# A change to a kernel

A Trainium2 kernel in raw Bass. Each change is traced through the code before it is run; then its result is given, and at the end why.

## The inputs

The reference program's inputs, by name, type and shape:

~~~text
x: float32 [8, 256, 128]
ctx_1024: float32 [8, 512, 128]
L0_attn_Wq: float32 [128, 128]
L0_attn_bq: float32 [128]
L0_attn_Wk: float32 [128, 128]
L0_attn_bk: float32 [128]
L0_attn_Wv: float32 [128, 128]
L0_attn_bv: float32 [128]
L0_attn_Wo: float32 [128, 128]
L0_attn_bo: float32 [128]
L0_xattn_Wq: float32 [128, 128]
L0_xattn_bq: float32 [128]
L0_xattn_Wk: float32 [128, 128]
L0_xattn_bk: float32 [128]
L0_xattn_Wv: float32 [128, 128]
L0_xattn_bv: float32 [128]
L0_xattn_Wo: float32 [128, 128]
L0_xattn_bo: float32 [128]
L0_ffn_router_w: float32 [8, 128]
L0_ffn_gate_w: float32 [8, 352, 128]
L0_ffn_up_w: float32 [8, 352, 128]
L0_ffn_down_w: float32 [8, 128, 352]
~~~

## The kernel

This version passes the check below. Parts that the changes do not touch are left out, as marked.

~~~python
from contextlib import ExitStack
import concourse.bass as bass
from concourse import mybir
F32 = mybir.dt.float32
F32R = mybir.dt.float32r
I32 = mybir.dt.int32
U32 = mybir.dt.uint32
ALU = mybir.AluOpType
ACT = mybir.ActivationFunctionType
AX = mybir.AxisListType
P = 128
LN_EPS = 1e-5
H, E = 16, 8
G, J = 4, 4
SCALE = 1.0 / float(E) ** 0.5
CEILING = 30.0
CH = 16
END = ("y2", "x2T", "lg")
PROJ = ("q2", "k2", "v2", "nq", "nk")
SELF = ("qk1", "v1", "s1", "p1T", "y1", "x1T")
SLOTS = {0: (("q2", "X"),), 1: (("k2", "Y"),), 2: (("qk1", "X"),), 3: (("v2", "Y"), ("worst", "Y")), 4: (("v1", "X"),),
         5: (("s1", "Y"),), 6: (("y2", "X"),), 7: (("p1T", "Y"),), 8: (("nq", "X"),), 9: (("y1", "Y"),), 10: (("nk", "X"),),
         11: (("x2T", "X"),), 12: (("lg", "X"),), 13: (("x1T", "Y"),)}
ORDER = tuple(s for n in range(CH) for s in SLOTS.get(n, ()))
BANK = dict(ORDER)
LOOP = (2, 6)
def parts(i, B):
    return ((END if 1 <= i <= B else ()) + (PROJ if 0 <= i + 1 < B else ()) + (SELF if 0 <= i + 2 < B else ())
            + (("worst",) if i == B else ()))
def fill_numbers(B):
    at, count = {}, {"X": 0, "Y": 0}
    for i in range(-2, B + 1):
        for step, bank in ORDER:
            if step in parts(i, B):
                count[bank] += 1
                at[step, i] = count[bank]
    return at
def wait_apart(eng, w, sem, count):
    if isinstance(count, int):
        eng.wait_ge(sem, count)
        return
    eng.compute_val(count)
    eng.wait_ge(w["sem"], w["n"])
    eng.wait_ge(sem, count)
def attention(nc, ctx, w, io):
    B, S, D = io["x"].shape
    SC = io["ctxT"].shape[1] // B
    QT, KT = S // P, SC // P
    x_t = io["x"].rearrange("b (t p) d -> b p t d", p=P)
    at = fill_numbers(B)
    lo, hi = LOOP
    def number(step, i, back=0):
        if isinstance(i, int):
            return at[step, i - back]
        first = at[step, lo - back]
        each = at[step, lo + 1] - at[step, lo]
        return first + each * (i - lo)
# ... lines 58 to 61 left out
    def x1T_of(b):
        return w["x1T"][:, bass.ds(b, 1)].rearrange("p b s -> p (b s)")
    def sb(name, shape, dt=F32):
        return ctx.enter_context(nc.sbuf_tensor(name, shape, dt))
    def sem(name):
        return ctx.enter_context(nc.semaphore(name))
# ... lines 68 to 70 left out
    qkT1 = sb("qkT1", [P, 2, S])
    v1 = sb("v1", [P, QT, D])
    negmax1 = sb("negmax1", [P, QT])
    shift1 = sb("shift1", [P, QT])
    p1 = sb("p1", [P, QT, S])
    sum1 = sb("sum1", [P, QT])
    rsum1 = sb("rsum1", [P, QT])
    p1T = sb("p1T", [P, QT, S])
    bv_cols = sb("bv_cols", [P, P])
    wvo = sb("wvo", [P, 2, D])
# ... lines 81 to 97 left out
    oS = sb("oS", [P, G, S])
    oT = sb("oT", [P, 2, S])
    rden = sb("rden", [P, S])
    aT = sb("aT", [P, S])
# ... lines 102 to 106 left out
    x2s = sb("x2s", [P, QT, D])
    x2T = sb("x2T", [P, S])
    half = sb("half", [P, QT])
    qd = nc.dram_tensor("q_parts", [2, P, S], F32).ap()
    kd = nc.dram_tensor("k_parts", [2, P, SC], F32).ap()
    od = nc.dram_tensor("outputs_and_sums", [2 * E, G, J, S], F32).ap()
    psS = ctx.enter_context(nc.psum_tensor("psS", [P, 2, J * S], F32))
    psO = ctx.enter_context(nc.psum_tensor("psO", [P, G, S], F32))
    psX = ctx.enter_context(nc.psum_tensor("psX", [P, 512], F32))
    psY = ctx.enter_context(nc.psum_tensor("psY", [P, 512], F32))
    ps = {"X": psX, "Y": psY}
    filled = {"X": sem("X_filled"), "Y": sem("Y_filled")}
    taken = {"X": sem("X_taken"), "Y": sem("Y_taken")}
    xT_in, xrow_in, ctx_in = sem("xT_in"), sem("xrow_in"), sem("ctx_in")
    xb_ready, rstd1_ready, x1b_ready, rstd2_ready, x2_stored = (
        sem(n) for n in ("xb_ready", "rstd1_ready", "x1b_ready", "rstd2_ready", "x2_stored"))
    negmax_ready, shift_ready, rsum_ready = sem("negmax_ready"), sem("shift_ready"), sem("rsum_ready")
    t1_ready, st1_ready, mv1_ready, ve1_ready, x1_ready = (
# ... lines 125 to 127 left out
    qhigh_ready, khigh_ready, rden_ready = sem("qhigh_ready"), sem("khigh_ready"), sem("rden_ready")
    o_out, att_in, aT_ready = sem("outputs_out"), sem("outputs_in"), sem("aT_ready")
    bv_ready, wvo_done, wvo_ready = sem("bv_cols_ready"), sem("wvo_done"), sem("wvo_ready")
    norms_ready, worst_ready, worst_all_ready = sem("norm_products_ready"), sem("worst_ready"), sem("worst_of_all_ready")
# ... lines 132 to 134 left out
    sq_ready, sk_ready = sem("sq_ready"), sem("sk_ready")
    heads_ready, vaug_cleared = sem("heads_ready"), sem("vaug_cleared")
    kd_in, qd_in, kst_in, qrep_in, qst_ready = (sem(n) for n in ("kd_in", "qd_in", "kst_in", "qrep_in", "qst_ready"))
    scores_done, probs_ready, pv_done, o_taken = (sem(n) for n in ("scores_done", "probs_ready", "pv_done", "o_taken"))
    block = ctx.enter_context(nc.Block())
    def rounds(eng, one):
        for i in range(-2, lo):
            one(i, i % 2, parts(i, B))
        with eng.Fori(0, (hi - lo) // 2) as r:
            for p in range(2):
                one(lo + p + 2 * r, p, parts(lo, B))
        for i in range(hi, B + 1):
            one(i, i % 2, parts(i, B))
    @block.sync
    def _(sp):
        for dst, src in w["first_loads"]:
            sp.dma_start(dst, src).then_inc(w["first_in"], 16)
        load_x = lambda b: sp.dma_start(xTb[:], io["xT"][:, bass.ds(b * S, S)]).then_inc(xT_in, 16)
        load_rows = lambda b: sp.dma_start(xrow[:], x_t[bass.ds(b, 1)].rearrange("b p t d -> p (b t) d")).then_inc(xrow_in, 16)
        load_ctx = lambda b: sp.dma_start(ctxb[:], io["ctxT"][:, bass.ds(b * SC, SC)]).then_inc(ctx_in, 16)
        load_x(0)
        load_rows(0)
        load_ctx(0)
        def one(i, p, steps):
            if "qk1" in steps and (not isinstance(i, int) or i > -2):
                sp.wait_ge(filled[BANK["v1"]], number("v1", i, 1))
                load_x(i + 2)
                sp.wait_ge(xb_ready, i + 2)
                load_rows(i + 2)
            if "y2" in steps:
                sp.wait_ge(o_taken, 2 * i)
                if not isinstance(i, int) or i > 1:
                    sp.wait_ge(att_in, 16 * (i - 1))
                for j in range(J):
                    sp.dma_start(od[:, :, j], oS[32 * j:32 * j + 2 * E]).then_inc(o_out, 16)
            if isinstance(i, int) and i == 0:
                sp.wait_ge(w["empty_ready"], 3)
                for dst, src in w["background"]:
                    sp.dma_start(dst, src).then_inc(w["background_in"], 16)
            if "k2" in steps:
                q = 1 - p
                for n in (number("k2", i), number("q2", i), 64 * (i + 1), 16 * (i + 2), CH * i, 64 * i, i - 1, number("v2", i)):
                    sp.compute_val(n)
                if not isinstance(i, int) or i >= 0:
                    sp.wait_ge(kst_in, 64 * (i + 1))
                    sp.wait_ge(qrep_in, 64 * (i + 1))
                sp.wait_ge(taken["X"], number("q2", i))
                sp.dma_start(qd.rearrange("c p s -> p c s"), qsplit[:].bitcast(F32)).then_inc(qd_in, 16)
                sp.wait_ge(taken["Y"], number("k2", i))
                sp.dma_start(kd.rearrange("c p s -> p c s"), ksplit[:].bitcast(F32)).then_inc(kd_in, 16)
                sp.wait_ge(qd_in, 16 * (i + 2))
                if not isinstance(i, int) or i >= 0:
                    sp.wait_ge(qst_ready, i + 1)
                for c in range(4):
                    sp.dma_start(qrep[32 * c:32 * c + 32],
                                 qd[c // 2].rearrange("(g r) s -> r g s", g=G)).then_inc(qrep_in, 16)
            if "y2" in steps:
                sp.wait_ge(o_out, 64 * i)
                if not isinstance(i, int) or i > 1:
                    sp.wait_ge(aT_ready, i - 1)
                sp.dma_start(oT[:], od.rearrange("(n e) g j s -> (e g j) n s", n=2)).then_inc(att_in, 16)
            if "k2" in steps:
                sp.wait_ge(kd_in, 16 * (i + 2))
                if not isinstance(i, int) or i >= 1:
                    sp.wait_ge(scores_done, CH * i)
                for c in range(4):
                    sp.dma_start(kst[32 * c:32 * c + 32, q].bitcast(F32),
                                 kd[c % 2].rearrange("(g r) s -> r g s", g=G)).then_inc(kst_in, 16)
                if not isinstance(i, int) or i + 2 < B:
                    sp.wait_ge(filled["Y"], number("v2", i))
                    load_ctx(i + 2)
        rounds(sp, one)
    @block.tensor
    def _(pe):
        def mm(out_, l, r, start=True, stop=True, **k):
            return nc.tensor.matmul(out_, l, r, start=start, stop=stop, **k)
        def step(name, i, p):
            bank = ps[BANK[name]]
            fill = number(name, i)
            if not isinstance(fill, int) or fill > 1:
                pe.wait_ge(taken[BANK[name]], fill - 1)
            if name == "qk1":
                pe.wait_ge(xT_in, 16 * (i + 3))
                mm(bank[:, 0:S], w["wq1"], xTb[:])
                last = mm(bank[:, S:2 * S], w["wk1"], xTb[:])
            elif name == "v1":
                if isinstance(i, int) and i == -2:
                    pe.wait_ge(w["sem"], w["n"])
                    mm(psO[:, 0, 0:D], w["wv1T"], w["wo1"])
# ... lines 224 to 226 left out
                for n in range(QT):
                    last = mm(bank[:, n * D:(n + 1) * D], xTb[:, n * P:(n + 1) * P], wvo[:, 0])
            elif name == "s1":
                pe.wait_ge(taken[BANK["qk1"]], number("qk1", i))
                for n in range(QT):
                    last = mm(bank[:, n * S:(n + 1) * S], qkT1[:, 0, n * P:(n + 1) * P], qkT1[:, 1, :])
            elif name == "p1T":
                for kt in range(QT):
                    for n in range(QT):
                        last = nc.tensor.transpose(bank[:, kt * S + n * P:kt * S + (n + 1) * P],
                                                   p1[:, n, kt * P:(kt + 1) * P], w["ident"])
            elif name == "y1":
                pe.wait_ge(taken[BANK["v1"]], number("v1", i))
                for n in range(QT):
                    for kt in range(QT):
                        last = mm(bank[:, n * D:(n + 1) * D], p1T[:, kt, n * P:(n + 1) * P], v1[:, kt, :], start=kt == 0, stop=kt == QT - 1)
            elif name == "x1T":
                pe.wait_ge(x1_ready, i + 3)
                for n in range(QT):
                    last = nc.tensor.transpose(bank[:, n * P:(n + 1) * P], x1[:, n, :], w["ident"])
            elif name == "q2":
                pe.wait_ge(taken[BANK["x1T"]], number("x1T", i, 1))
                last = mm(bank[:, 0:S], w["wq2"][:], x1T_of(i + 1))
            elif name == "k2":
                pe.wait_ge(ctx_in, 16 * (i + 2))
                last = mm(bank[:], w["wk2"][:], ctxb[:])
            elif name == "v2":
                for n in range(KT):
                    last = mm(bank[:, n * D:(n + 1) * D], ctxb[:, n * P:(n + 1) * P], w["wv2"][:])
            elif name == "nq":
                if isinstance(i, int) and i == -1:
                    pe.wait_ge(heads_ready, 1)
                pe.wait_ge(sq_ready, i + 2)
                last = mm(bank[:, 0:S], w["heads"][:], sq[:])
            elif name == "nk":
                pe.wait_ge(sk_ready, i + 2)
                last = mm(bank[:], w["heads"][:], sk[:])
            elif name == "y2":
                pe.wait_ge(aT_ready, i)
                for n in range(QT):
                    last = mm(bank[:, n * D:(n + 1) * D], aT[:, n * P:(n + 1) * P], w["wo2"][:])
            elif name == "x2T":
                pe.wait_ge(x2_ready, i)
                for n in range(QT):
# ... lines 271 to 274 left out
            else:
                pe.wait_ge(taken["X"], number("x2T", i))
                for n in range(QT):
                    last = mm(bank[:, 8 * n:8 * n + 8], x2T[:, n * P:(n + 1) * P], w["router"][:])
            last.then_inc(filled[BANK[name]], 1)
        def scores(i, p, c):
            g, kt = c // KT, c % KT
            if c == 0:
                pe.wait_ge(kst_in, 64 * (i + 1))
                pe.wait_ge(qst_ready, i + 1)
            if c >= 2 or not isinstance(i, int) or i > 0:
                pe.wait_ge(probs_ready, CH * i + c - 1)
            for jj in range(J // 2):
                last = mm(psS[:, c % 2, jj * 2 * S:(jj + 1) * 2 * S], kst[:, p, g, kt * P:(kt + 1) * P],
                          qst[:, p, g, 2 * jj:2 * jj + 2, :])
            last.then_inc(scores_done, 1)
        def times_v(i, p, c):
            g, kt = c // KT, c % KT
            if c % 8 == 0 and (not isinstance(i, int) or i > 0):
                pe.wait_ge(o_taken, 2 * i - 1 + c // 8)
            pe.wait_ge(probs_ready, CH * i + c + 1)
            for j in range(J):
                last = mm(psO[32 * j:32 * j + 32, g, :], vaug[:, p, kt, G * g + j, :], p2[:, c % NP2, j * S:(j + 1) * S],
                          start=kt == 0, stop=kt == KT - 1, tile_position=(0, 32 * j), skip_group_check=True)
            last.then_inc(pv_done, 1)
        def one(i, p, steps):
            cross = not isinstance(i, int) or 0 <= i < B
            for c in range(CH):
                if cross and c + 1 < CH:
                    scores(i, p, c + 1)
                if cross and c == CH - 1 and "k2" in steps:
                    scores(i + 1, 1 - p, 0)
                for name, _ in SLOTS.get(c, ()):
                    if name in steps:
                        step(name, i, p)
                if cross:
                    times_v(i, p, c)
            if isinstance(i, int) and i == -1:
                pe.wait_ge(vaug_cleared, 2)
                scores(0, 0, 0)
# ... lines 315 to 317 left out
    def _(act):
        def one(i, p, steps):
            cross = not isinstance(i, int) or 0 <= i < B
            for c in range(CH):
                if cross:
                    act.wait_ge(scores_done, CH * i + c + 1)
                    if c >= NP2 or not isinstance(i, int) or i > 0:
                        act.wait_ge(pv_done, CH * i + c + 1 - NP2)
                    nc.scalar.activation(p2[:, c % NP2, :], psS[:, c % 2, :], ACT.Exp, scale=SCALE,
                                         bias=-CEILING).then_inc(probs_ready, 1)
                if c == 3 and "qk1" in steps:
                    bank = ps[BANK["qk1"]]
                    act.wait_ge(filled[BANK["qk1"]], number("qk1", i))
                    nc.scalar.activation(qkT1[:, 0, :], bank[:, 0:S], ACT.Identity, bias=w["bcol"][:, 0:1])
                    nc.scalar.activation(qkT1[:, 1, :], bank[:, S:2 * S], ACT.Identity,
                                         bias=w["bcol"][:, 1:2]).then_inc(taken[BANK["qk1"]], 1)
                    if isinstance(i, int) and i == -2:
                        act.wait_ge(wvo_done, 1)
                        nc.scalar.activation(wvo[:].rearrange("p n d -> p (n d)"), psO[:, 0, 0:2 * D], ACT.Identity).then_inc(wvo_ready, 1)
                if c == 6 and "s1" in steps:
                    act.wait_ge(shift_ready, i + 3)
                    for n in range(QT):
                        last = nc.scalar.activation(p1[:, n, :], psY[:, n * S:(n + 1) * S], ACT.Exp, scale=SCALE,
                                                    bias=shift1[:, n:n + 1], accum_out=sum1[:, n:n + 1])
                    last.then_inc(taken["Y"], 1)
# ... lines 343 to 347 left out
    def _(dve):
        V = nc.vector
        def read(name, i):
            dve.wait_ge(filled[BANK[name]], number(name, i))
            return ps[BANK[name]]
        def took(name, ins):
            ins.then_inc(taken[BANK[name]], 1)
        def split(name, i, dst, n, bias, high_ready):
            bank = read(name, i)
            V.tensor_scalar(dst[:, 0, :], bank[:, 0:n], bias, None, ALU.add).then_inc(high_ready, 1)
            dve.wait_ge(high_ready, i + 2)
            took(name, V.scalar_tensor_tensor(dst[:, 1, :], bank[:, 0:n], bias, dst[:, 0, :].bitcast(F32),
                                              ALU.add, ALU.subtract))
        def statistics(src, src_ready, st, st_ready, mv, mv_ready, ve, ve_ready, count):
            dve.wait_ge(src_ready, count)
            for n in range(QT):
                last = V.bn_stats(st[:, n, :], src[:, n, :])
            last.then_inc(st_ready, 1)
            wait_apart(dve, w, st_ready, count)
            for n in range(QT):
                last = V.bn_aggr(mv[:, n, :], st[:, n, :])
            last.then_inc(mv_ready, 1)
            dve.wait_ge(mv_ready, count)
            V.tensor_scalar(ve[:], mv[:, :, 1], LN_EPS, None, ALU.add).then_inc(ve_ready, 1)
        def outputs(half, count):
            dve.wait_ge(pv_done, count)
            V.tensor_copy(oS[:, 2 * half:2 * half + 2], psO[:, 2 * half:2 * half + 2]).then_inc(o_taken, 1)
        def step(name, i, p):
# ... lines 376 to 395 left out
            elif name == "y2":
# ... lines 397 to 401 left out
                statistics(t2, t2_ready, st2, st2_ready, mv2, mv2_ready, ve2, ve2_ready, i)
            elif name == "s1":
                bank = read(name, i)
                V.tensor_reduce(negmax1[:], bank[:].rearrange("p (t k) -> p t k", t=QT), AX.X, ALU.max,
                                negate=True).then_inc(negmax_ready, 1)
                dve.wait_ge(negmax_ready, i + 3)
                V.tensor_scalar(shift1[:], negmax1[:], SCALE, None, ALU.mult).then_inc(shift_ready, 1)
            elif name == "nq":
                took(name, V.tensor_reduce(w["qnorm"][:, bass.ds(i + 1, 1)], read(name, i)[:, 0:S], AX.X, ALU.max))
            elif name == "nk":
                took(name, V.tensor_reduce(w["knorm"][:, bass.ds(i + 1, 1)], read(name, i)[:], AX.X, ALU.max))
            elif name == "p1T":
                bank = read(name, i)
                V.reciprocal(rsum1[:], sum1[:]).then_inc(rsum_ready, 1)
                took(name, V.tensor_copy(p1T[:].rearrange("p t d -> p (t d)"), bank[:]))
            elif name == "x2T":
                took(name, V.tensor_copy(x2T[:], read(name, i)[:, 0:S]))
            elif name == "y1":
                bank = read(name, i)
                dve.wait_ge(xb_ready, i + 3)
                dve.wait_ge(rsum_ready, i + 3)
                for n in range(QT):
# ... lines 424 to 426 left out
                dve.wait_ge(t1_ready, i + 3)
                dve.sem_inc(taken[BANK[name]], 1)
                statistics(t1, t1_ready, st1, st1_ready, mv1, mv1_ready, ve1, ve1_ready, i + 3)
            elif name == "worst":
                bank = read(name, i)
                V.tensor_reduce(worst_all[:], bank[0:1, 0:P], AX.X, ALU.max).then_inc(worst_all_ready, 1)
                dve.wait_ge(worst_all_ready, 1)
                dve.sem_inc(taken[BANK[name]], 1)
                V.tensor_scalar(w["unbounded"][:], worst_all[:], 0.98 * (CEILING / SCALE) ** 2, 0.0,
                                ALU.is_le, ALU.is_equal).then_inc(w["decided"], 1)
            elif name == "lg":
                took(name, V.tensor_copy(w["logits"][:, bass.ds(QT * (i - 1), QT), :],
                                         read(name, i)[:, 0:8 * QT].rearrange("p (t e) -> p t e", t=QT)))
            elif name == "x1T":
                dve.wait_ge(rstd1_ready, i + 3)
                if not isinstance(i, int) or i > -2:
                    dve.wait_ge(x1b_ready, i + 2)
                for n in range(QT):
# ... lines 445 to 447 left out
        def x1b_of(b):
            return w["x1b"][:, bass.ds(b, 1)].rearrange("p b t d -> p (b t) d")
        def one(i, p, steps):
            cross = not isinstance(i, int) or 0 <= i < B
            if not isinstance(i, int) or i >= 1:
                outputs(1, CH * i)
            if isinstance(i, int) and i == B:
                V.tensor_tensor(prod[:], w["qnorm"][:], w["knorm"][:], ALU.mult).then_inc(norms_ready, 1)
                dve.wait_ge(norms_ready, 1)
                V.tensor_reduce(worst[:], prod[:], AX.X, ALU.max).then_inc(worst_ready, 1)
            for c in range(CH):
                for name, _ in SLOTS.get(c, ()):
                    if name in steps and name != "qk1":
                        step(name, i, p)
                if c == 5 and "y2" in steps:
                    dve.wait_ge(att_in, 16 * i)
                    V.reciprocal(rden[:], oT[:, 1]).then_inc(rden_ready, 1)
                    dve.wait_ge(rden_ready, i)
                    V.tensor_tensor(aT[:], oT[:, 0], rden[:], ALU.mult).then_inc(aT_ready, 1)
                if c == 8 and "y2" in steps:
                    dve.wait_ge(rstd2_ready, i)
                    if not isinstance(i, int) or i >= 2:
                        dve.wait_ge(x2_stored, i - 1)
                    for n in range(QT):
                        last = V.tensor_scalar(x2s[:, n, :], t2[:, n, :], mv2[:, n, 0:1], rstd2[:, n:n + 1], ALU.subtract, ALU.mult)
                    last.then_inc(x2_ready, 1)
                if c == 9 and cross:
                    if not isinstance(i, int) or i >= 1:
                        dve.wait_ge(o_out, 64 * i)
                    outputs(0, CH * i + 8)
        dve.wait_ge(w["sem"], w["n"])
        dve.wait_ge(w["first_in"], 16 * len(w["first_loads"]))
        V.tensor_scalar(bv_cols[:], w["route_consts"]["ones"], w["bcol"][:, 4:5], None, ALU.mult).then_inc(bv_ready, 1)
        V.tensor_copy(w["heads"][:], w["same_head"]).then_inc(heads_ready, 1)
        rounds(dve, one)
    @block.gpsimd
    def _(pool):
        Q = nc.gpsimd
        def one(i, p, steps):
            if "qk1" in steps:
                pool.wait_ge(xrow_in, 16 * (i + 3))
                if not isinstance(i, int) or i > -2:
                    pool.wait_ge(t1_ready, i + 2)
                Q.tensor_tensor(xb[:], xrow[:], w["bo1"][:].unsqueeze(1).broadcast_to([P, QT, D]), ALU.add).then_inc(xb_ready, 1)
            if "k2" in steps:
                if not isinstance(i, int) or i >= 0:
                    pool.wait_ge(filled["X"], number("nk", i, 1))
                pool.wait_ge(khigh_ready, i + 2)
                Q.tensor_tensor(sk[:], ksplit[:, 0, :].bitcast(F32), ksplit[:, 0, :].bitcast(F32), ALU.mult).then_inc(sk_ready, 1)
                pool.wait_ge(qhigh_ready, i + 2)
                Q.tensor_tensor(sq[:], qsplit[:, 0, :].bitcast(F32), qsplit[:, 0, :].bitcast(F32), ALU.mult).then_inc(sq_ready, 1)
            if "y2" in steps:
                pool.wait_ge(ve2_ready, i)
                Q.tensor_tensor(rstd2[:], ve2[:], half[:], ALU.pow).then_inc(rstd2_ready, 1)
            if "k2" in steps:
                pool.wait_ge(qrep_in, 64 * (i + 2))
                if not isinstance(i, int) or i >= 1:
                    wait_apart(pool, w, scores_done, CH * i)
                for j in range(J):
                    last = Q.tensor_scalar(qst[:, 1 - p, :, j, :], qrep[:], w["place"][:, j:j + 1], 1.0, ALU.mult, ALU.mult)
                last.then_inc(qst_ready, 1)
            if "y2" in steps:
                pool.wait_ge(x2_ready, i)
                Q.tensor_copy(w["x2"][:, bass.ds(QT * (i - 1), QT), 0:D], x2s[:]).then_inc(x2_stored, 1)
            if "qk1" in steps:
                pool.wait_ge(ve1_ready, i + 3)
                Q.tensor_tensor(rstd1[:], ve1[:], half[:], ALU.pow).then_inc(rstd1_ready, 1)
                pool.wait_ge(x1_ready, i + 3)
                Q.tensor_tensor(x1b_of(i + 2), x1[:], w["bo2"][:].unsqueeze(1).broadcast_to([P, QT, D]), ALU.add).then_inc(x1b_ready, 1)
        def x1b_of(b):
            return w["x1b"][:, bass.ds(b, 1)].rearrange("p b t d -> p (b t) d")
# ... lines 519 to 523 left out
        Q.iota(w["x2"][:, :, D:D + 4].bitcast(I32), [[P, B * QT], [0, 4]], base=0, channel_multiplier=1).then_inc(w["empty_ready"], 1)
        pool.wait_ge(w["sem"], w["n"])
        rounds(pool, one)
        pool.wait_ge(x2_stored, B)
def exact_attention(nc, ctx, w, io):
    B, S, D = io["x"].shape
    SC = io["ctxT"].shape[1] // B
    QT, KT = S // P, SC // P
    CHUNKS, MAXIMA = G * KT, H * QT
    def sb(name, shape, dt=F32):
        return ctx.enter_context(nc.sbuf_tensor(name, shape, dt))
    def sem(name):
        return ctx.enter_context(nc.semaphore("e_" + name))
# ... lines 537 to 554 left out
    x2s = sb("e_x2s", [P, QT, D])
    x2T = sb("e_x2T", [P, S])
    half = sb("e_half", [P, QT])
    qd = nc.dram_tensor("e_q_parts", [2, P, S], F32).ap()
    kd = nc.dram_tensor("e_k_parts", [2, P, SC], F32).ap()
    md = nc.dram_tensor("e_m_parts", [H, 2, S], F32).ap()
    psS = ctx.enter_context(nc.psum_tensor("e_psS", [P, 2, J * S], F32))
    psO = ctx.enter_context(nc.psum_tensor("e_psO", [P, G, S], F32))
    psX = ctx.enter_context(nc.psum_tensor("e_psX", [P, 512], F32))
    psY = ctx.enter_context(nc.psum_tensor("e_psY", [P, 512], F32))
    cleared, vaug_cleared, start = sem("cleared"), sem("vaug_cleared"), sem("batch_may_start")
    names = ("q2", "k2", "v2", "mT", "T0", "T1", "aT", "y2", "x2T", "lg")
    done = {n: sem(n + "_done") for n in names}
    took = {n: sem(n + "_taken") for n in names}
# ... lines 569 to 574 left out
    CLEARED = 5
    def for_batches(eng, one, prepare=lambda: None):
        eng.wait_ge(w["decided"], 1)
        flag = eng.value_load(w["unbounded"][0:1, 0:1], min_val=0, max_val=1)
        with eng.If(flag > 0):
            prepare()
            with eng.Fori(0, B) as b:
                eng.wait_ge(start, b + CLEARED)
                one(b)
    block = ctx.enter_context(nc.Block())
    @block.sync
    def _(sp):
        def one(b):
            sp.dma_start(ctxb[:], io["ctxT"][:, bass.ds(b * SC, SC)]).then_inc(ctx_in, 16)
            sp.wait_ge(took["k2"], b + 1)
            sp.dma_start(kd.rearrange("c p s -> p c s"), ksplit[:].bitcast(F32)).then_inc(kd_in, 16)
            sp.wait_ge(took["q2"], b + 1)
            sp.dma_start(qd.rearrange("c p s -> p c s"), qsplit[:].bitcast(F32)).then_inc(qd_in, 16)
            sp.wait_ge(kd_in, 16 * (b + 1))
            for c, part in enumerate((0, 1, 0)):
                sp.dma_start(kst[32 * c:32 * c + 32].bitcast(F32), kd[part].rearrange("(g r) s -> r g s", g=G)).then_inc(kst_in, 16)
            sp.wait_ge(qd_in, 16 * (b + 1))
            for c, part in enumerate((0, 0, 1)):
                for j in range(J):
                    r = 32 * c + E * j
                    sp.dma_start(qst[r:r + E, :, j, :].bitcast(F32),
                                 qd[part].rearrange("(g r) s -> r g s", g=G)[E * j:E * j + E]).then_inc(qst_in, 16)
            sp.wait_ge(took["mT"], b + 1)
            sp.dma_start(md, msplit[:].bitcast(F32)).then_inc(md_in, 16)
            sp.wait_ge(md_in, 16 * (b + 1))
            for j in range(J):
                r = 96 + E * j
                sp.dma_start(qst[r:r + 2, :, j, :].bitcast(F32),
                             md[G * j:G * j + G].rearrange("g r s -> r g s")).then_inc(mst_in, 16)
        for_batches(sp, one)
    @block.tensor
    def _(pe):
        def mm(out_, l, r, start_=True, stop=True, **k):
            return nc.tensor.matmul(out_, l, r, start=start_, stop=stop, **k)
        def one(b):
            x1T_b = w["x1T"][:, bass.ds(b, 1)].rearrange("p b s -> p (b s)")
            pe.wait_ge(ctx_in, 16 * (b + 1))
            mm(psY[:], w["wk2"][:], ctxb[:]).then_inc(done["k2"], 1)
            mm(psX[:, 0:S], w["wq2"][:], x1T_b).then_inc(done["q2"], 1)
            pe.wait_ge(took["q2"], b + 1)
            for t in range(KT):
                last = mm(psX[:, t * D:(t + 1) * D], ctxb[:, t * P:(t + 1) * P], w["wv2"][:])
            last.then_inc(done["v2"], 1)
            pe.wait_ge(took["k2"], b + 1)
            pe.wait_ge(took["v2"], b + 1)
            pe.wait_ge(kst_in, 48 * (b + 1))
            pe.wait_ge(qst_in, 192 * (b + 1))
            for n in range(MAXIMA):
                g, j, t = n // (J * QT), n // QT % J, n % QT
                if n >= 2:
                    pe.wait_ge(max_taken, MAXIMA * b + n - 1)
                mm((psY, psX)[n % 2][:], qst[0:96, g, j, t * P:(t + 1) * P], kst[0:96, g, :]).then_inc(max_done, 1)
            pe.wait_ge(max_taken, MAXIMA * (b + 1))
            for t in range(QT):
                last = nc.tensor.transpose(psY[0:H, t * P:(t + 1) * P], m2[:, t].rearrange("p j g -> p (j g)"), w["ident"])
            last.then_inc(done["mT"], 1)
            pe.wait_ge(mst_in, 64 * (b + 1))
            for c in range(CHUNKS):
                g, kt = c // KT, c % KT
                if c >= 2:
                    pe.wait_ge(probs_ready, CHUNKS * b + c - 1)
                for jj in range(J // 2):
                    last = mm(psS[:, c % 2, jj * 2 * S:(jj + 1) * 2 * S], kst[:, g, kt * P:(kt + 1) * P], qst[:, g, 2 * jj:2 * jj + 2, :])
                last.then_inc(scores_done, 1)
                pe.wait_ge(probs_ready, CHUNKS * b + c + 1)
                for j in range(J):
                    last = mm(psO[32 * j:32 * j + 32, g, :], vaug[:, kt, G * g + j, :], p2[:, c % 2, j * S:(j + 1) * S],
                              start_=kt == 0, stop=kt == KT - 1, tile_position=(0, 32 * j), skip_group_check=True)
                last.then_inc(pv_done, 1)
            pe.wait_ge(o_taken, b + 1)
            for n, (name, bank) in enumerate((("T0", psX), ("T1", psY))):
                for g in range(G):
                    last = nc.tensor.transpose(bank[:, g * P:(g + 1) * P], oS[:, g, n * P:(n + 1) * P], w["ident"])
                last.then_inc(done[name], 1)
            pe.wait_ge(took["T1"], b + 1)
            for n in range(QT):
                last = nc.tensor.transpose(psX[:, n * P:(n + 1) * P], att[:, n].rearrange("p e h -> p (e h)"), w["ident"])
            last.then_inc(done["aT"], 1)
            pe.wait_ge(took["aT"], b + 1)
            for n in range(QT):
                last = mm(psY[:, n * D:(n + 1) * D], aT[:, n * P:(n + 1) * P], w["wo2"][:])
            last.then_inc(done["y2"], 1)
            pe.wait_ge(x2_ready, b + 1)
            for n in range(QT):
                last = nc.tensor.transpose(psX[:, n * P:(n + 1) * P], x2s[:, n, :], w["ident"])
            last.then_inc(done["x2T"], 1)
            pe.wait_ge(took["x2T"], b + 1)
            for n in range(QT):
                last = mm(psY[:, 8 * n:8 * n + 8], x2T[:, n * P:(n + 1) * P], w["router"][:])
            last.then_inc(done["lg"], 1)
        for_batches(pe, one)
    @block.scalar
    def _(act):
        def one(b):
            for c in range(CHUNKS):
                if c >= 2:
                    act.wait_ge(pv_done, CHUNKS * b + c - 1)
                act.wait_ge(scores_done, CHUNKS * b + c + 1)
                nc.scalar.activation(p2[:, c % 2, :], psS[:, c % 2, :], ACT.Exp, scale=SCALE).then_inc(probs_ready, 1)
        for_batches(act, one)
    @block.vector
    def _(dve):
        V = nc.vector
        def prepare():
            V.memset(kst[96:128].rearrange("p g s -> p (g s)").bitcast(F32), 1.0).then_inc(start, 1)
            V.memset(qst[:].rearrange("p g j s -> p (g j s)").bitcast(F32), 0.0).then_inc(start, 1)
        LINKS = 10
        def one(b):
            links = [0]
            def link(ins):
                links[0] += 1
                ins.then_inc(step_done, 1)
                wait_apart(dve, w, step_done, LINKS * b + links[0])
            def read(name, bank):
                dve.wait_ge(done[name], b + 1)
                return bank
            def split(name, dst, bank, n, bias):
                read(name, bank)
                link(V.tensor_scalar(dst[:, 0, :], bank[:, 0:n], bias, None, ALU.add))
                V.scalar_tensor_tensor(dst[:, 1, :], bank[:, 0:n], bias, dst[:, 0, :].bitcast(F32),
                                       ALU.add, ALU.subtract).then_inc(took[name], 1)
            split("k2", ksplit, psY, SC, w["bcol"][:, 3:4])
            split("q2", qsplit, psX, S, w["bcol"][:, 2:3])
            V.tensor_tensor(vaug[:, :, :, 0:E], read("v2", psX)[:].rearrange("p (t h e) -> p t h e", t=KT, h=H),
                            w["bv2"][:].rearrange("p (h e) -> p h e", h=H).unsqueeze(1).broadcast_to([P, KT, H, E]),
                            ALU.add).then_inc(took["v2"], 1)
            for n in range(MAXIMA):
                g, j, t = n // (J * QT), n // QT % J, n % QT
                dve.wait_ge(max_done, MAXIMA * b + n + 1)
                V.tensor_reduce(m2[:, t, j, g:g + 1], (psY, psX)[n % 2][:], AX.X, ALU.max).then_inc(max_taken, 1)
            read("mT", psY)
            link(V.tensor_scalar(msplit[:, 0, :], psY[0:H, 0:S], -1.0, None, ALU.mult))
            V.scalar_tensor_tensor(msplit[:, 1, :], psY[0:H, 0:S], -1.0, msplit[:, 0, :].bitcast(F32),
                                   ALU.mult, ALU.subtract).then_inc(took["mT"], 1)
            dve.wait_ge(pv_done, CHUNKS * (b + 1))
            V.tensor_copy(oS[:], psO[:]).then_inc(o_taken, 1)
            for n, (name, bank) in enumerate((("T0", psX), ("T1", psY))):
                T = read(name, bank)[:].rearrange("p (h c) -> p h c", c=32)
                link(V.reciprocal(rden[:, n, :], T[:, :, E]))
                V.tensor_tensor(att[:, n].rearrange("p e h -> p h e"), T[:, :, 0:E], rden[:, n, :].unsqueeze(2).broadcast_to([P, H, E]),
                                ALU.mult).then_inc(took[name], 1)
            V.tensor_copy(aT[:], read("aT", psX)[:, 0:S]).then_inc(took["aT"], 1)
            link(V.tensor_tensor(t2[:], read("y2", psY)[:, 0:QT * D].rearrange("p (t d) -> p t d", t=QT),
                                 w["x1b"][:, bass.ds(b, 1)].rearrange("p b t d -> p (b t) d"), ALU.add))
            for n in range(QT):
                last = V.bn_stats(st2[:, n, :], t2[:, n, :])
            link(last)
            for n in range(QT):
                last = V.bn_aggr(mv2[:, n, :], st2[:, n, :])
            link(last)
            V.tensor_scalar(ve2[:], mv2[:, :, 1], LN_EPS, None, ALU.add).then_inc(ve2_ready, 1)
            dve.wait_ge(rstd2_ready, b + 1)
            for n in range(QT):
                last = V.tensor_scalar(x2s[:, n, :], t2[:, n, :], mv2[:, n, 0:1], rstd2[:, n:n + 1], ALU.subtract, ALU.mult)
            last.then_inc(x2_ready, 1)
            dve.wait_ge(x2_ready, b + 1)
            link(V.tensor_copy(w["x2"][:, bass.ds(QT * b, QT), 0:D], x2s[:]))
            V.tensor_copy(x2T[:], read("x2T", psX)[:, 0:S]).then_inc(took["x2T"], 1)
            link(V.tensor_copy(w["logits"][:, bass.ds(QT * b, QT), :],
                               read("lg", psY)[:, 0:8 * QT].rearrange("p (t e) -> p t e", t=QT)))
            assert links[0] == LINKS
            dve.sem_inc(start, 1)
        for_batches(dve, one, prepare)
    @block.gpsimd
    def _(pool):
        Q = nc.gpsimd
        def prepare():
            Q.memset(vaug[:, :, :, E:32], 0.0).then_inc(vaug_cleared, 1)
            pool.wait_ge(vaug_cleared, 1)
            Q.memset(vaug[:, :, :, E:E + 1], 1.0).then_inc(start, 1)
            Q.memset(half[:], -0.5).then_inc(start, 2)
        def one(b):
            pool.wait_ge(ve2_ready, b + 1)
            Q.tensor_tensor(rstd2[:], ve2[:], half[:], ALU.pow).then_inc(rstd2_ready, 1)
        for_batches(pool, one, prepare)
def experts(nc, ctx, w, io):
    out = io["out"].rearrange("b s d -> (b s) d")
    NTOK, D = out.shape
    NT, NE, F = NTOK // P, w["logits"].shape[2], w["gu"].shape[2] // 2
    NS = w["slots"].shape[0] // P
    FC = w["down"].shape[2]
    tail = F - (FC - 1) * P
    def sb(name, shape, dt=F32):
        return ctx.enter_context(nc.sbuf_tensor(name, shape, dt))
    def sem(name):
        return ctx.enter_context(nc.semaphore(name))
# ... lines 766 to 772 left out
    before = sb("before", [P, NE, NT])
# ... lines 774 to 785 left out
    LEAD = 6
# ... lines 787 to 800 left out
    psX = ctx.enter_context(nc.psum_tensor("psXs", [P, 512], F32))
    psG = ctx.enter_context(nc.psum_tensor("psG", [P, 2, 512], F32))
    psU = ctx.enter_context(nc.psum_tensor("psU", [P, 2, 512], F32))
    psH = ctx.enter_context(nc.psum_tensor("psH", [P, 512], F32))
    psY = ctx.enter_context(nc.psum_tensor("psYs", [P, 2, 512], F32))
# ... lines 806 to 818 left out
    def pipeline(eng, one):
        loops = (NS - 1 - LEAD) // 2
        for s in range(LEAD):
            one(s, s % 2, s // 2)
        with eng.Fori(0, loops) as r:
            for p in range(2):
                one(LEAD + p + 2 * r, p, LEAD // 2 + r)
        for s in range(LEAD + 2 * loops, NS + 3):
            one(s, s % 2, s // 2)
    def inside(s, back):
        return not isinstance(s, int) or 0 <= s - back < NS
    def of(tiles, s):
        return tiles[:, bass.ds(s, 1)].rearrange("p s c -> p (s c)")
    @block.vector
    def _(dve):
        V = nc.vector
        steps = [0]
        def link(ins):
            steps[0] += 1
            ins.then_inc(routed, 1)
            dve.wait_ge(routed, steps[0])
        def by_expert(a):
            return a.unsqueeze(1).broadcast_to([P, NT, NE])
# ... lines 842 to 867 left out
        def one(s, p, h):
            if inside(s, 0):
                dve.wait_ge(silu_ready, s + 1)
                if inside(s, 2):
                    dve.wait_ge(hT_done, s - 1)
                V.tensor_tensor(hid[:, p, 0:F], silu[:, p, :], psU[:, p, 0:F], ALU.mult).then_inc(hid_ready, 1)
            if inside(s, 3):
                dve.wait_ge(rstd3_ready, s - 2)
                if inside(s, 5):
                    dve.wait_ge(stored[1 - p], 16 * (h - 2 + p))
                V.tensor_scalar(y3[:, 1 - p], t3[:, 1 - p], mv3[:, 1 - p, 0:1], rstd3[:, 1 - p:2 - p],
                                ALU.subtract, ALU.mult).then_inc(y3_ready, 1)
            if inside(s, 2):
                dve.wait_ge(y_done, s - 1)
                if isinstance(s, int) and s == 2:
                    dve.wait_ge(xs_in, 16)
                V.tensor_tensor(t3[:, p], psY[:, p, 0:D], of(xs, s - 2)[:, 0:D], ALU.add).then_inc(t3_ready, 1)
                dve.wait_ge(t3_ready, s - 1)
                V.bn_stats(st3[:, p], t3[:, p]).then_inc(st3_ready, 1)
                wait_apart(dve, w, st3_ready, s - 1)
                V.bn_aggr(mv3[:, p], st3[:, p]).then_inc(mv3_ready, 1)
                dve.wait_ge(mv3_ready, s - 1)
                V.tensor_scalar(ve3[:, p:p + 1], mv3[:, p, 1:2], LN_EPS, None, ALU.add).then_inc(ve3_ready, 1)
# ... lines 891 to 893 left out
        def mm(out_, l, r, start=True, stop=True):
            return nc.tensor.matmul(out_, l, r, start=start, stop=stop)
# ... lines 896 to 901 left out
        def turn(p, h):
            pe.wait_ge(x_turn_in[p], 16 * (h + 1))
            nc.tensor.transpose(psX[:, 0:P], x_turn[:, p, :], w["ident"]).then_inc(xT_done, 1)
        def one(s, p, h):
            if inside(s, 0):
                e = pe.value_load(expert[0:1, bass.ds(s, 1)], min_val=0, max_val=NE - 1)
                pe.wait_ge(xT_taken, s + 1)
                if inside(s, 2):
                    pe.wait_ge(hid_ready, s - 1)
                for n, bank in ((0, psG), (1, psU)):
                    last = mm(bank[:, p, 0:F], xsT[:, p, :], w["gu"][:, bass.ds(e, 1), n * F:(n + 1) * F].rearrange("k e n -> k (e n)"))
                last.then_inc(gu_done, 1)
            if inside(s, -1):
                turn(1 - p, h + p)
            if inside(s, 2):
                e = pe.value_load(expert[0:1, bass.ds(s - 2, 1)], min_val=0, max_val=NE - 1)
                pe.wait_ge(hT_taken, s - 1)
                if inside(s, 4):
                    pe.wait_ge(t3_ready, s - 3)
                for n in range(FC):
                    k = P if n < FC - 1 else tail
                    last = mm(psY[:, p, 0:D], hidT[0:k, p, n, :], w["down"][0:k, bass.ds(e, 1), n, :].rearrange("k e n -> k (e n)"),
                              start=n == 0, stop=n == FC - 1)
                last.then_inc(y_done, 1)
            if inside(s, 1):
                pe.wait_ge(hid_ready, s)
                if inside(s, 2):
                    pe.wait_ge(hT_taken, s - 1)
                for n in range(FC):
                    last = nc.tensor.transpose(psH[:, n * P:(n + 1) * P], hid[:, 1 - p, n * P:(n + 1) * P], w["ident"])
                last.then_inc(hT_done, 1)
# ... lines 933 to 937 left out
        def turned(s, p):
            act.wait_ge(xT_done, s + 1)
            if inside(s, 2):
                act.wait_ge(gu_done, s - 1)
            nc.scalar.activation(xsT[:, p, :], psX[:, 0:P], ACT.Identity).then_inc(xT_taken, 1)
        def one(s, p, h):
            if inside(s, 0):
                act.wait_ge(gu_done, s + 1)
                if inside(s, 2):
                    act.wait_ge(hid_ready, s - 1)
                nc.scalar.activation(silu[:, p, :], psG[:, p, 0:F], ACT.Silu).then_inc(silu_ready, 1)
            if inside(s, -1):
                turned(s + 1, 1 - p)
            if inside(s, 1):
                act.wait_ge(hT_done, s)
                if inside(s, 3):
                    act.wait_ge(y_done, s - 2)
                nc.scalar.activation(hidT[:, 1 - p].rearrange("p n t -> p (n t)"), psH[:, 0:FC * P], ACT.Identity).then_inc(hT_taken, 1)
# ... lines 956 to 958 left out
    def _(sp):
        sp.wait_ge(scattered, 16 * NT)
        def one(s, p, h):
            if inside(s, 0):
                if inside(s, 2):
                    sp.wait_ge(xT_done, s - 1)
                sp.dma_start(x_turn[:, p], of(tile_rows, s)[:, 0:D]).then_inc(x_turn_in[p], 16)
            if isinstance(s, int) and s == 1:
                sp.dma_start(xs[:], tile_rows).then_inc(xs_in, 16)
        pipeline(sp, one)
    @block.gpsimd
    def _(pool):
        nc.gpsimd.memset(half3[:], -0.5).then_inc(half_set, 1)
        pool.wait_ge(half_set, 1)
        pool.wait_ge(slot_ready, 1)
        pool.wait_ge(w["background_in"], 16 * len(w["background"]))
        for t in range(NT):
            nc.gpsimd.indirect_dma_start(out=w["slots"], out_offset=bass.IndirectOffsetOnAxis(ap=slot[:, t:t + 1], axis=0),
                                         in_=w["x2"][:, t, :], in_offset=None).then_inc(scattered, 16)
        def one(s, p, h):
            if inside(s, 2):
                pool.wait_ge(ve3_ready, s - 1)
                nc.gpsimd.tensor_tensor(rstd3[:, p:p + 1], ve3[:, p:p + 1], half3[:], ALU.pow).then_inc(rstd3_ready, 1)
            if inside(s, 3):
                Q = nc.gpsimd
                if inside(s, 5):
                    pool.wait_ge(stored[1 - p], 16 * (h - 2 + p))
                Q.tensor_copy(token[:, 1 - p:2 - p], of(xs, s - 3)[:, D:D + 1].bitcast(U32)).then_inc(token_ready, 1)
                wait_apart(pool, w, token_ready, s - 2)
                pool.wait_ge(y3_ready, s - 2)
                Q.indirect_dma_start(out=out, out_offset=bass.IndirectOffsetOnAxis(ap=token[:, 1 - p:2 - p], axis=0),
                                     in_=y3[:, 1 - p, :], in_offset=None, bounds_check=NTOK - 1,
                                     oob_is_err=False).then_inc(stored[1 - p], 16)
        pipeline(pool, one)
        for p in range(2):
            pool.wait_ge(stored[p], 16 * ((NS + 1 - p) // 2))
def decoder_layer(nc, x, xT, ctxT, first_weights, weights, bias_rows, gate_up, down, out):
    B, S, D = x.shape
    NT = B * S // P
    NE, F = down.shape[0], down.shape[1]
    NS = NT + NE - 1
    io = {"x": x, "xT": xT, "ctxT": ctxT, "out": out}
    with ExitStack() as whole:
        def sb(name, shape, dt=F32):
            return whole.enter_context(nc.sbuf_tensor(name, shape, dt))
        w = {"heads": sb("heads", [P, P], F32R)}
        route = {}
        def columns(tile, parts_):
            at = 0
            for into, name, n in parts_:
                into[name] = tile[:, at:at + n]
                at += n
            assert at == tile.shape[1]
# ... lines 1012 to 1022 left out
        w["x1T"] = sb("x1T", [P, B, S])
# ... lines 1024 to 1028 left out
        w["slots"] = nc.dram_tensor("slots", [NS * P, D + 4], F32).ap()
# ... lines 1030 to 1034 left out
        w["decided"] = whole.enter_context(nc.semaphore("decided"))
        w["first_in"] = whole.enter_context(nc.semaphore("first_weights_in"))
# ... lines 1037 to 1041 left out
        w["sem"] = whole.enter_context(nc.semaphore("weights_in"))
        w["background_in"] = whole.enter_context(nc.semaphore("background_in"))
        w["empty_ready"] = whole.enter_context(nc.semaphore("empty_ready"))
# ... lines 1045 to 1050 left out
def _laid_out(x, ctx_1024, **inputs):
    import numpy as np
    plain = np.ascontiguousarray
    B, S, D = x.shape
    NE, F, _ = inputs["L0_ffn_gate_w"].shape
    NT = B * S // P
    out = {"x": plain(x), "xT": plain(x.reshape(B * S, D).T), "ctxT": plain(ctx_1024.reshape(-1, D).T)}
    W = lambda layer, n: inputs[f"L0_{layer}_W{n}"]
# ... lines 1059 to 1068 left out
    out["weights"] = np.concatenate(
# ... lines 1070 to 1072 left out
        + f32(p[:, None] // E == p[None, :] // E,
# ... lines 1074 to 1076 left out
              np.tile(np.arange(NE * NT) % NT != 0, (P, 1)),
              np.tile(np.arange(NE, 0, -1), (P, 1)),
              np.ones((P, NE)),
              np.tile(np.arange(NT) * P, (P, 1)),
              np.tile(np.arange(NT + NE - 1), (P, 1))), axis=1)
    out["bias_rows"] = np.concatenate([b("attn", "o"), b("xattn", "v"), b("xattn", "o")])
    return out
def kernel(**inputs):
    import numpy as np
    import concourse.bacc as bacc
    from concourse.bass_utils import run_bass_kernel_spmd
    nc = bacc.Bacc("TRN2", target_bir_lowering=False, num_devices=1)
    arrays = _laid_out(**{k: np.asarray(v) for k, v in inputs.items()})
    args = {n: nc.dram_tensor(n, a.shape, mybir.dt.from_np(a.dtype), kind="ExternalInput").ap() for n, a in arrays.items()}
    shape = inputs["x"].shape
    out = nc.dram_tensor("out", shape, F32, kind="ExternalOutput").ap()
    decoder_layer(nc, out=out, **args)
    r = run_bass_kernel_spmd(nc, [arrays], core_ids=[0])
    return r.results[0]["out"]
~~~

## The check

Each version is built for the chip and then run in the instruction-level simulator with its race detector on. The run must end, and the outputs must be finite and agree with the reference within bounds. A version can fail by a data race, a semaphore race, a deadlock, NaN or inf, wrong values, a read of memory that it has not written, or a refusal by the build. The simulator fills memory that was never written with NaN and refuses most reads of bytes that still belong to an earlier tile.

## Change 1, to the kernel above

~~~diff
--- before.py
+++ after.py
@@ -19,8 +19,8 @@
 PROJ = ("q2", "k2", "v2", "nq", "nk")
 SELF = ("qk1", "v1", "s1", "p1T", "y1", "x1T")
 SLOTS = {0: (("q2", "X"),), 1: (("k2", "Y"),), 2: (("qk1", "X"),), 3: (("v2", "Y"), ("worst", "Y")), 4: (("v1", "X"),),
-         5: (("s1", "Y"),), 6: (("y2", "X"),), 7: (("p1T", "Y"),), 8: (("nq", "X"),), 9: (("y1", "Y"),), 10: (("nk", "X"),),
-         11: (("x2T", "X"),), 12: (("lg", "X"),), 13: (("x1T", "Y"),)}
+         5: (("s1", "Y"),), 6: (("y2", "X"),), 7: (("p1T", "Y"),), 8: (("nq", "X"),), 9: (("y1", "Y"),), 10: (("x2T", "X"),),
+         11: (("nk", "Y"),), 12: (("lg", "X"),), 13: (("x1T", "Y"),)}
 ORDER = tuple(s for n in range(CH) for s in SLOTS.get(n, ()))
 BANK = dict(ORDER)
 LOOP = (2, 6)
@@ -156,17 +156,17 @@
         load_rows(0)
         load_ctx(0)
         def one(i, p, steps):
-            if "qk1" in steps and (not isinstance(i, int) or i > -2):
-                sp.wait_ge(filled[BANK["v1"]], number("v1", i, 1))
-                load_x(i + 2)
-                sp.wait_ge(xb_ready, i + 2)
-                load_rows(i + 2)
             if "y2" in steps:
                 sp.wait_ge(o_taken, 2 * i)
                 if not isinstance(i, int) or i > 1:
                     sp.wait_ge(att_in, 16 * (i - 1))
                 for j in range(J):
                     sp.dma_start(od[:, :, j], oS[32 * j:32 * j + 2 * E]).then_inc(o_out, 16)
+            if "qk1" in steps and (not isinstance(i, int) or i > -2):
+                sp.wait_ge(filled[BANK["v1"]], number("v1", i, 1))
+                load_x(i + 2)
+                sp.wait_ge(xb_ready, i + 2)
+                load_rows(i + 2)
             if isinstance(i, int) and i == 0:
                 sp.wait_ge(w["empty_ready"], 3)
                 for dst, src in w["background"]:
@@ -182,18 +182,18 @@
                 sp.dma_start(qd.rearrange("c p s -> p c s"), qsplit[:].bitcast(F32)).then_inc(qd_in, 16)
                 sp.wait_ge(taken["Y"], number("k2", i))
                 sp.dma_start(kd.rearrange("c p s -> p c s"), ksplit[:].bitcast(F32)).then_inc(kd_in, 16)
+            if "y2" in steps:
+                sp.wait_ge(o_out, 64 * i)
+                if not isinstance(i, int) or i > 1:
+                    sp.wait_ge(aT_ready, i - 1)
+                sp.dma_start(oT[:], od.rearrange("(n e) g j s -> (e g j) n s", n=2)).then_inc(att_in, 16)
+            if "k2" in steps:
                 sp.wait_ge(qd_in, 16 * (i + 2))
                 if not isinstance(i, int) or i >= 0:
                     sp.wait_ge(qst_ready, i + 1)
                 for c in range(4):
                     sp.dma_start(qrep[32 * c:32 * c + 32],
                                  qd[c // 2].rearrange("(g r) s -> r g s", g=G)).then_inc(qrep_in, 16)
-            if "y2" in steps:
-                sp.wait_ge(o_out, 64 * i)
-                if not isinstance(i, int) or i > 1:
-                    sp.wait_ge(aT_ready, i - 1)
-                sp.dma_start(oT[:], od.rearrange("(n e) g j s -> (e g j) n s", n=2)).then_inc(att_in, 16)
-            if "k2" in steps:
                 sp.wait_ge(kd_in, 16 * (i + 2))
                 if not isinstance(i, int) or i >= 1:
                     sp.wait_ge(scores_done, CH * i)
@@ -471,7 +471,7 @@
                     for n in range(QT):
                         last = V.tensor_scalar(x2s[:, n, :], t2[:, n, :], mv2[:, n, 0:1], rstd2[:, n:n + 1], ALU.subtract, ALU.mult)
                     last.then_inc(x2_ready, 1)
-                if c == 9 and cross:
+                if c == 12 and cross:
                     if not isinstance(i, int) or i >= 1:
                         dve.wait_ge(o_out, 64 * i)
                     outputs(0, CH * i + 8)
~~~

### Trace

1. Hunks in order.
   - `SLOTS`: `x2T` moves to slot 10 and stays on X. `nk` moves to slot 11 and goes from X to Y. This alters `ORDER`, `BANK`, every fill number, and psX/psY with their `filled` and `taken` semaphores.
   - Sync, first hunk: the `od` stores (waits on `o_taken`, `att_in`) now precede `load_x` and `load_rows`.
   - Sync, second hunk: the `oT` load (waits on `o_out`, `aT_ready`) now precedes the `qrep` loads.
   - Vector: `outputs(0, ...)` moves from c == 9 to c == 12, touching psO, oS and `o_taken`.

2. Fill numbers under the new table, by hand.
   - i=-2: X has qk1 1, v1 2. Y has s1 1, p1T 2, y1 3, x1T 4.
   - i=-1: X has q2 3, qk1 4, v1 5, nq 6. Y has k2 5, v2 6, s1 7, p1T 8, y1 9, nk 10, x1T 11.
   - i=0: X has q2 7, qk1 8, v1 9, nq 10. Y has k2 12, v2 13, s1 14, p1T 15, y1 16, nk 17, x1T 18.
   - i=1: X has q2 11, qk1 12, v1 13, y2 14, nq 15, x2T 16, lg 17. Y has k2 19 through nk 24 and x1T 25.
   - i=2: X is q2 18 to lg 24, and Y is k2 26 to x1T 32. Both banks advance by 7 per steady round, so the linear form in `number` holds.

3. Do the users of `nk` follow the new bank? The tensor engine takes `ps[BANK[name]]`, waits on `taken[BANK[name]]` and increments `filled[BANK[name]]`. Vector uses `read` and `took`, which also go through `BANK`. At i=-1, `nk` waits for Y taken 9, the explicit increment after y1, and x1T waits for 10. Vector visits slot 11 before slot 13, so those two agree. psY is 512 fp32 wide, and `nk` writes `bank[:]`, as k2 does there.

4. Which lines name a bank literally? `lg` waits on `taken["X"]` for x2T, still X: 16 at i=1, fine. The Scalar s1 read uses psY and `taken["Y"]`, still right. Sync uses "X" for q2 and "Y" for k2 and v2, still right. Pool has `pool.wait_ge(filled["X"], number("nk", i, 1))`, and that number now counts Y fills while the semaphore counts X fills.

5. What does that Pool wait ask for at its first use? `k2` is in the steps at i=-1, but the guard `i >= 0` skips the wait there; `sk_ready` and `sq_ready` reach 1. At i=0 the number is at["nk", -1] = 10, so Pool waits until `filled["X"]` reaches 10. X fill 10 is `nq` of i=0, from step 2.

6. Can X reach 10 some other way? The printed increments of `filled["X"]` in the pipeline come from `last.then_inc(filled[BANK[name]], 1)`, one per step. Through v1 of i=0 it stands at 9, and `nq` is the next X fill. Before it, the tensor engine executes `pe.wait_ge(sq_ready, i + 2)`, which is 2 at i=0. The second increment of `sq_ready` is on Pool's multiply into `sq`, below the wait of step 5 in the same round. Pool therefore waits for `nq`, while `nq` waits for Pool. The queue is in order, so neither passes, and no later X fill can arrive first.

7. Is i=0 with `k2` really run? `parts(0, B)` includes PROJ when 1 < B, and `LOOP = (2, 6)` with the literal rounds around it needs more batches than that. The old table had nk of i=-1 at X 7, which needed nothing from Pool's round 0; the new number does.

8. Sync order. At i=1, `o_taken` 2 needs outputs(0) of round 0 and outputs(1) at the start of round 1, and neither needs the loads that were moved behind it. The `oT` load needs `o_out` 64, given by the four stores above it; at i=2 it also needs `aT_ready` 1, made at c == 5 of round 1. No cycle arises there.

9. Vector's later `outputs(0)`. The tensor engine's c == 8 wait is `o_taken` 2i, met by outputs(1) at the round start; the next round's c == 0 wait is 2(i+1)-1, met by outputs(0) at c == 12. Its `pv_done` 16i+8 needs nothing after slot 12. `o_out` 64i comes from the early Sync stores. This closes as well.

10. Vector slots 376 to 395 are left out, including most of the k2 and q2 handling; nothing there could raise `sq_ready`, which Pool must raise after its own blocked wait. Up to round 0 the printed order shows no earlier race from these hunks.

11. The cycle of step 6 is independent of timing and is met at i=0, before the loop or any output. Vector then stalls at its `nq` read, and the other queues stall behind it. The forecast is a hang in the first cross-attention round.

Verdict before the run: it deadlocks (chance of passing: 2 in 100).

### Result

The version deadlocked.

~~~text
DeadlockException: Deadlock detected!
simulate(): machine quiescent with 28 timeline(s) still parked — deadlock:
  Core 0: PE waits for PL, PL waits for PE.
  The program has branches, so an instruction said to be still to come may never run.
  Core 0: PE is stuck at I-506 (Matmult, kernel.py:210): sq_ready (Sem142) is 1 and must be >= 2. PL I-2740 (TensorTensor, kernel.py:498) would add 1, but comes 2 instructions after I-2737, where PL is stuck; 4 more instructions would add to it.
  Core 0: PL is stuck at I-2737 (EventSemaphore, just before kernel.py:496): X_filled (Sem105) is 9 and must b
~~~

## Trying a fix

Steps 5 and 6 found it: PL I-2737 is the Pool wait that reads X_filled at 9 (its bound is cut off), and PE I-506 is `nq`, with sq_ready 1 against 2. The wait needs the semaphore of `BANK["nk"]`; no other printed literal is stale.

~~~diff
--- before.py
+++ after.py
@@ -492,5 +492,5 @@
             if "k2" in steps:
                 if not isinstance(i, int) or i >= 0:
-                    pool.wait_ge(filled["X"], number("nk", i, 1))
+                    pool.wait_ge(filled[BANK["nk"]], number("nk", i, 1))
                 pool.wait_ge(khigh_ready, i + 2)
                 Q.tensor_tensor(sk[:], ksplit[:, 0, :].bitcast(F32), ksplit[:, 0, :].bitcast(F32), ALU.mult).then_inc(sk_ready, 1)
~~~

At i=0 Pool now needs Y fill 10, made by `nk` of round -1 without Pool's round 0, so the cycle opens. That increment also follows `nq` in the tensor queue, so both `sk` and `sq` are free. The later `rden_ready` wait orders the last `knorm` column. Left-out Vector lines remain the main risk; a pass is likely. Chance of passing: 88 in 100.

The patched version passed the check.

The run confirms the one-line repair together with all hunks of the change; it was not run on a chip, and no hunk was tested alone. The patch cures the fault: the wait counts the Y fill that ends the last read of `sk`, and the `nq` read of `sq` comes earlier in the tensor queue. It takes back no part of the change and adds no wait. The printed code shows no other place to mend. The worry about left-out Vector lines was a guess; the pass bears out no fault there.

## Why change 1 failed

Where `number` supplies the count of a wait on a bank's semaphore, the wait stands for that step's fill only when the semaphore is that of the step's bank. `number` follows the table, while Pool's semaphore was a literal. This rule comes from the code, and the runs bear it out.

Before the change `nk` was an X fill, number 7 for round -1, issued after `nq` at 6. One X count covered both reads, and neither fill needed Pool's round 0. A chip would hang too (not run): the Trainium skill's hang-debugging page lists unsatisfiable semaphore waits as a cause.

The trace in hindsight. The forecast of the trace was right, and by the real cause. Steps 4, 5 and 6 decided it and hold. Recounting the fill tables, one phrase is false: step 1 says that the table change alters every fill number, but all those of i=-2 stay as they were, and at i=-1 those of every step that stays in the table except `nk` and x1T. Nothing later in the trace rests on it. The patched version keeps the moved Sync blocks and the later `outputs(0, ...)`, so the pass agrees with steps 8 and 9 in the simulator. Vector's stall in step 11 follows from the code but is not in the printed message.

To carry over. When a step moves to another PSUM bank in a table that also numbers the fills, check each wait that pairs `number(step, ...)` with a literal bank semaphore. Check too whether one wait had covered two steps, and whether the order of the tensor queue still lets it cover both.
